# Warm-up transposes on the tensor engine at the start of setup and around the last group's tail, and an earlier Exp table load on the scalar engine

A Trainium2 kernel in raw Bass, reviewed for correctness before it was run.

## The reference

~~~python
import numpy as np
import jax
import jax.numpy as jnp
def _softmax(x, axis=-1):
    return jax.nn.softmax(x, axis=axis)
def _gelu(x):
    return jax.nn.gelu(x, approximate=True)
def _silu(x):
    return jax.nn.silu(x)
def _sigmoid(x):
    return jax.nn.sigmoid(x)
def _layernorm(x, axis=-1, eps=1e-05):
    m = jnp.mean(x, axis=axis, keepdims=True)
    v = jnp.var(x, axis=axis, keepdims=True)
    return (x - m) / jnp.sqrt(v + eps)
def _scatter_add(tgt, idx, src, axis=0):
    return tgt.at[idx].add(src)
def _segment_sum(src, seg, n):
    return jax.ops.segment_sum(src, seg, n)
kernel_name = 'mk_adj_preln_d2_adj_r2_a79ab7'
def setup_inputs(seed: int=0):
    np.random.seed(seed)
    _w = jnp.asarray
    def _rec_inputs():
        import jax
        import jax.numpy as jnp
        _gk = jax.random.key(seed)
        x = 7.22e-05 + 1 * jax.random.normal(jax.random.fold_in(_gk, 1), (16, 512, 128), jnp.float32)
        _w = (1.0 + jnp.arange(512, dtype=jnp.float32)) ** (-0.5)
        _w = _w / _w.mean()
        _pij = jnp.clip(0.00390625 * _w[:, None] * _w[None, :], 0.0, 1.0)
        _a = jax.random.uniform(jax.random.fold_in(_gk, 2), (512, 512)) < _pij
        _a = jnp.logical_or(_a, jnp.swapaxes(_a, -1, -2))
        _a = jnp.logical_or(_a, jnp.eye(512, dtype=bool))
        _af = _a.astype(jnp.float32)
        _af = _af * jax.random.uniform(jax.random.fold_in(_gk, 3), (512, 512), jnp.float32, 0.05, 0.000976562)
        adj = _af
        return (x, adj)
    x, adj = _rec_inputs()
    def _L0_gnn_setup():
        import jax, jax.numpy as jnp
        import numpy as np
        N_STEPS = 8
        SPATIAL_SCALE = 1.0
        key = jax.random.key(seed)
        ks = jax.random.split(key, 6)
        B, N, D = (32, 512, 128)
        x = jax.random.normal(ks[0], (B, N, D), dtype=jnp.float32)
        adj_mx = jax.random.uniform(ks[1], (N, N), dtype=jnp.float32) / N
        alpha_train = jnp.ones((N,), dtype=jnp.float32)
        w = jnp.eye(D, dtype=jnp.float32) + 0.01 * jax.random.normal(ks[2], (D, D), dtype=jnp.float32)
        d = jax.random.uniform(ks[3], (D,), dtype=jnp.float32)
        fc_in_w = jax.random.normal(ks[4], (D, D), dtype=jnp.float32) * (1.0 / np.sqrt(D))
        fc_in_b = jnp.zeros((D,), dtype=jnp.float32)
        return {'x': x, 'adj_mx': adj_mx, 'alpha_train': alpha_train, 'w': w, 'd': d, 'fc_in_w': fc_in_w, 'fc_in_b': fc_in_b, 'vt': 0}
    _L0_gnn_all = _L0_gnn_setup()
    _L0_gnn_in = {k: v for k, v in _L0_gnn_all.items() if k in ('alpha_train', 'w', 'd', 'fc_in_w', 'fc_in_b')}
    del _L0_gnn_all
    def _L1_gnn_setup():
        import jax, jax.numpy as jnp
        import numpy as np
        B, N, IN_DIM, OUT_DIM, H = (2, 2048, 128, 128, 4)
        HEAD_DIM = OUT_DIM // H
        EDGE_P = 0.01
        key = jax.random.key(seed)
        k1, k2, k3 = jax.random.split(key, 3)
        h = jax.random.normal(k1, (B, N, IN_DIM), dtype=jnp.float32)
        W = jax.random.normal(k2, (IN_DIM, 3 * OUT_DIM), dtype=jnp.float32) / np.sqrt(IN_DIM)
        adj = (jax.random.uniform(k3, (N, N)) < EDGE_P).astype(jnp.float32)
        adj = jnp.maximum(adj, jnp.eye(N, dtype=jnp.float32))
        return {'h': h, 'W': W, 'adj': adj}
    _L1_gnn_all = _L1_gnn_setup()
    _L1_gnn_in = {k: v for k, v in _L1_gnn_all.items() if k in ('W',)}
    del _L1_gnn_all
    return {'x': x, 'adj': adj, 'L0_gnn_alpha_train': _L0_gnn_in['alpha_train'], 'L0_gnn_w': _L0_gnn_in['w'], 'L0_gnn_d': _L0_gnn_in['d'], 'L0_gnn_fc_in_w': _L0_gnn_in['fc_in_w'], 'L0_gnn_fc_in_b': _L0_gnn_in['fc_in_b'], 'L1_gnn_W': _L1_gnn_in['W']}
def reference(x, adj, L0_gnn_alpha_train, L0_gnn_w, L0_gnn_d, L0_gnn_fc_in_w, L0_gnn_fc_in_b, L1_gnn_W):
    import jax
    import jax.numpy as jnp
    def _L0_gnn_ref(x, adj_mx, alpha_train, w, d, fc_in_w, fc_in_b, vt):
        import jax, jax.numpy as jnp
        import numpy as np
        N_STEPS = 8
        SPATIAL_SCALE = 1.0
        x0 = jax.lax.stop_gradient(x)
        h = jnp.einsum('bnd,ed->bne', x, fc_in_w) + fc_in_b
        alph = jax.nn.sigmoid(alpha_train)[:, None]
        d_clamped = jnp.clip(d, 0.0, 1.0)
        w_eff = w * d_clamped @ w.T
        dt = jnp.float32(SPATIAL_SCALE / N_STEPS)
        def euler_step(h, _):
            ax = jnp.einsum('nm,bmd->bnd', adj_mx, h)
            f = alph * 0.5 * (ax - h) + h @ w_eff - h + x0
            return (h + dt * f, None)
        h, _ = jax.lax.scan(euler_step, h, None, length=N_STEPS)
        return h
    def _L1_gnn_ref(h, W, adj):
        import jax, jax.numpy as jnp
        import numpy as np
        B, N, IN_DIM, OUT_DIM, H = (2, 2048, 128, 128, 4)
        HEAD_DIM = OUT_DIM // H
        EDGE_P = 0.01
        Bn, Nn, _ = h.shape
        qkv = h @ W
        qkv = qkv.reshape(Bn, Nn, 3, H, HEAD_DIM).transpose(2, 0, 3, 1, 4)
        q, k, v = (qkv[0], qkv[1], qkv[2])
        mask = jnp.where(adj == 0, -jnp.inf, 0.0)
        scores = jnp.einsum('bhid,bhjd->bhij', q, k) / np.sqrt(HEAD_DIM) + mask
        attn = jax.nn.softmax(scores, axis=-1)
        out = jnp.einsum('bhij,bhjd->bhid', attn, v)
        return out.transpose(0, 2, 1, 3).reshape(Bn, Nn, OUT_DIM)
    h = jnp.maximum(_layernorm(x, axis=-1), 0.0)
    x = x + _L0_gnn_ref(h, adj, L0_gnn_alpha_train, L0_gnn_w, L0_gnn_d, L0_gnn_fc_in_w, L0_gnn_fc_in_b, 0)
    h = jnp.maximum(_layernorm(x, axis=-1), 0.0)
    x = x + _L1_gnn_ref(h, L1_gnn_W, adj)
    return x
_drawn_inputs = setup_inputs
def setup_inputs(seed=0):
    import zlib
    import numpy as np
    out = dict(_drawn_inputs(seed))
    spreads = {'L0_gnn_alpha_train': (1.0, 0.2), 'L0_gnn_fc_in_b': (0.0, 0.1)}
    factors = {}
    for name, (base, spread) in spreads.items():
        noise = np.random.default_rng([zlib.crc32(name.encode()), seed]).standard_normal(out[name].shape)
        drawn = base * np.exp(spread * noise) if base else spread * noise
        out[name] = jnp.asarray(drawn.astype(out[name].dtype))
    for name, factor in factors.items():
        out[name] = (out[name] * factor).astype(out[name].dtype)
    return out
~~~

## The kernel before

This version passed the check below.

Parts that the change does not touch are left out, as marked.

~~~python
from collections import namedtuple
from contextlib import ExitStack
import concourse.bass as bass
from concourse import mybir
F32 = mybir.dt.float32
F32R = mybir.dt.float32r
ALU = mybir.AluOpType
ACT = mybir.ActivationFunctionType
B, N, D = 16, 512, 128
HEADS = 4
HD = D // HEADS
T = N // 128
GB = 4
NG = B // GB
STEPS = 8
DT = 1.0 / STEPS
NC = STEPS + 1
EPS = 1e-5
NEG = -1e30
SCALE = float(HD) ** -0.5
CW = D + 1
CREDIT = 1
LOOP_BATCHES = 2
def wait(eng, sem, value):
    if isinstance(value, int) and value <= 0:
        return
    eng.wait_ge(sem, value)
def nothing(*_):
    pass
Steps = namedtuple("Steps", "u v z y back tail", defaults=[nothing] * 6)
def settle(eng, waits_met):
    eng.sem_inc(waits_met, 1)
def batch_of(ap, b):
    return ap[b:b + 1] if isinstance(b, int) else ap[bass.ds(b, 1)]
def split3(eng, psum, pairs, first=True, last=True):
    mm = None
    for n, ((lh, ll), (rh, rl)) in enumerate(pairs):
        eng.matmul(psum, lh, rh, start=(first and n == 0), stop=False)
        eng.matmul(psum, lh, rl, start=False, stop=False)
        mm = eng.matmul(psum, ll, rh, start=False, stop=(last and n == len(pairs) - 1))
    return mm
class Norm:
    def __init__(self, sb, sem, name, eps):
        self.eps = eps
        self.stat = sb(name + "_stat", [128, T, 6], F32)
        self.mv = sb(name + "_mv", [128, T, 2], F32)
        self.std = sb(name + "_std", [128, T], F32)
        self.st_done, self.var_done, self.std_done, self.rs_done, self.norm_done = (
            sem(f"{name}_{what}") for what in ("st_done", "var_done", "std_done", "rs_done", "norm_done"))
def norm_stats(dve, nm, n, src, tiles):
    for t in tiles:
        ins = dve.bn_stats(nm.stat[:, t, :], src(t))
        if t == T - 1:
            ins.then_inc(nm.st_done, 1)
def norm_var(dve, nm, n):
    wait(dve, nm.st_done, n + 1)
    settle(dve, nm.waits_met)
    for t in range(T):
        last = dve.bn_aggr(nm.mv[:, t, :], nm.stat[:, t, :])
    last.then_inc(nm.var_done, 1)
def norm_root(act, nm, n):
    wait(act, nm.var_done, n + 1)
    act.activation(nm.std[:, :], nm.mv[:, :, 1], ACT.Sqrt, bias=nm.eps[:, 0:1]).then_inc(nm.std_done, 1)
def norm_recip(dve, nm, n):
    wait(dve, nm.std_done, n + 1)
    dve.reciprocal(nm.std[:, :], nm.std[:, :]).then_inc(nm.rs_done, 1)
    wait(dve, nm.rs_done, n + 1)
    wait(dve, nm.var_done, n + 1)
def norm_scale(dve, nm, src, dst, tiles):
    for t in tiles:
        ins = dve.tensor_scalar(dst(t), src(t), nm.mv[:, t, 0:1], nm.std[:, t:t + 1], ALU.subtract, ALU.mult)
        if t == T - 1:
            ins.then_inc(nm.norm_done, 1)
class FirstNorm:
    def __init__(self, sb, sem):
        self.x_ln = [sb(f"x_ln{i}", [128, T, D], F32) for i in range(2)]
        self.u0 = sb("u0", [128, GB, T, D], F32)
        self.u0_h = sb("u0_h", [128, GB, T, D])
        self.u0_l = sb("u0_l", [128, GB, T, D])
        eps = sb("eps", [128, 1], F32)
        self.norm = Norm(sb, sem, "ln1", eps)
        self.waits_met = self.norm.waits_met = sem("waits_met")
        self.eps_done = sem("eps_done")
        self.xl_in = [sem(f"xl_in{i}") for i in range(2)]
        self.u0_done, self.u0h_done, self.u0l_done = sem("u0_done"), sem("u0h_done"), sem("u0l_done")
        self.u_mm = sem("u_mm")
def first_norm_load(eng, ln, x, g, b):
    wait(eng, ln.norm.norm_done, GB * g + b - 1)
    eng.dma_start(ln.x_ln[b % 2][:, :, :],
                  batch_of(x, GB * g + b).rearrange("o (p t) d -> p (o t) d", t=T)).then_inc(ln.xl_in[b % 2], 16)
def first_norm_dve(dve, ln, g, b, part):
# ... lines 92 to 94 left out
    if part == 0:
        wait(dve, ln.xl_in[b % 2], 16 * (2 * g + b // 2 + 1))
        norm_stats(dve, ln.norm, n, src, range(T))
    elif part == 1:
        norm_var(dve, ln.norm, n)
    elif part == 2:
        norm_recip(dve, ln.norm, n)
        wait(dve, ln.u_mm, 3 * (n - GB) + 3)
        wait(dve, ln.u0l_done, n - GB + 1)
        norm_scale(dve, ln.norm, src, lambda t: ln.u0[:, b, t, :], range(T // 2))
    else:
        norm_scale(dve, ln.norm, src, lambda t: ln.u0[:, b, t, :], range(T // 2, T))
def first_norm_act(act, ln, g, b):
    n = GB * g + b
    wait(act, ln.norm.norm_done, n + 1)
    act.activation(ln.u0[:, b, :, :], ln.u0[:, b, :, :], ACT.Relu).then_inc(ln.u0_done, 1)
    wait(act, ln.u0_done, n + 1)
# ... lines 112 to 119 left out
def setup_block(nc, ctx, x, adj, alpha, w, d, fcw, fcb, wqkv, keep, ln):
    def sb(name, shape, dt=F32):
        return ctx.enter_context(nc.sbuf_tensor(name, shape, dt))
    def sem(name):
        return ctx.enter_context(nc.semaphore(name))
    a_nat = sb("a_nat", [128, T, N])
    alpha_sb = sb("alpha_sb", [128, T])
    s_col = sb("s_col", [128, T])
    table = sb("table", [128, 1])
    e_col = sb("e_col", [128, T])
    c_col = sb("c_col", [128, T])
# ... lines 131 to 143 left out
    c_rows = sb("c_rows", [3, 3 * D])
    ps_p = [ctx.enter_context(nc.psum_tensor(f"ps_p{i}", [128, 512], F32)) for i in range(4)]
    ps_c = ctx.enter_context(nc.psum_tensor("ps_c", [128, 3, 512], F32))
    ps_w = ctx.enter_context(nc.psum_tensor("ps_w", [128, 512], F32))
    adj_in = [sem(f"adj_in{t}") for t in range(T)]
    alpha_in, w_in, f_in, q_in = (sem(n) for n in ("alpha_in", "w_in", "f_in", "q_in"))
    exp_done, col_done, ident_done, coef_zero = (sem(n) for n in ("exp_done", "col_done", "ident_done", "coef_zero"))
    p_done, ph_done, pl_done = (sem(n) for n in ("p_done", "ph_done", "pl_done"))
    pow_mm, pow_h, pow_l = (sem(n) for n in ("pow_mm", "pow_h", "pow_l"))
    w_mm, w_done, table_in = sem("w_mm"), sem("w_done"), sem("table_in")
    coef_mm, coef_done, coef_ready = sem("coef_mm"), sem("coef_done"), sem("coef_ready")
    r_mm, r_h, r_l = sem("r_mm"), sem("r_h"), sem("r_l")
    row_mm, row_done, g_mm, g_done = (sem(n) for n in ("row_mm", "row_done", "g_mm", "g_done"))
    qw_h, qw_l, pick_done = sem("qw_h"), sem("qw_l"), sem("pick_done")
    ident = keep["ident"]
    def bank_g(t):
        return ps_c[:, t, 0:3 * D] if t < 3 else ps_p[3][:, 0:3 * D]
    block = ctx.enter_context(nc.Block())
    @block.sync
    def _(sp):
        for t in range(T):
            sp.dma_start(a_nat[:, t:t + 1, :], adj.rearrange("(p t) m -> p t m", t=T)[:, t:t + 1, :]).then_inc(adj_in[t], 16)
        sp.wait_ge(coef_zero, 2)
        sp.dma_start(coef[0][:, 1, 0:D], fcw).then_inc(f_in, 16)
        sp.dma_start(coef[0][:, 1, D:CW], fcb.rearrange("(p o) -> p o", o=1)).then_inc(f_in, 16)
        for b in range(GB):
            first_norm_load(sp, ln, x, 0, b)
            if b == 1:
                sp.dma_start(w_qkv[:, :], wqkv).then_inc(q_in, 16)
    @block.gpsimd
    def _(pool):
        pool.memset(ln.norm.eps[:, :], EPS).then_inc(ln.eps_done, 1)
        pool.memset(ident[:, :], 0.0).then_inc(ident_done, 1)
        pool.wait_ge(ident_done, 1)
        pool.affine_select(out=ident[:, :], in_=ident[:, :], compare_op=ALU.not_equal, fill=1.0,
                           base=0, pattern=[[-1, 128]], channel_multiplier=1).then_inc(ident_done, 1)
        for c in coef:
            pool.memset(c[:, :, :], 0.0).then_inc(coef_zero, 1)
        pool.memset(pick[:, :, :].bitcast(F32), 0.0).then_inc(pick_done, 1)
        pool.wait_ge(pick_done, 1)
        for j in range(2):
            pool.memset(pick[:, j, j + 1:j + 2].bitcast(F32), 1.0).then_inc(pick_done, 1)
        for t in range(T):
            pool.wait_ge(ph_done, t + 1)
            pool.tensor_tensor(p_l[:, t, :], p_nat[:, t, :], p_h[:, t, :].bitcast(F32), ALU.subtract).then_inc(pl_done, 1)
        for b in range(GB):
            first_norm_pool(pool, ln, 0, b)
    @block.scalar
    def _(act):
        act.dma_start(alpha_sb[:, :], alpha.rearrange("(p t) -> p t", t=T)).then_inc(alpha_in, 16)
        act.dma_start(w_sb[:, :], w).then_inc(w_in, 16)
        act.dma_start(d_sb[:, :], d.rearrange("(p o) -> p o", o=1)).then_inc(w_in, 16)
        act.wait_ge(ln.eps_done, 1)
        act.activation(table[:, :], ln.norm.eps[:, :], ACT.Exp).then_inc(table_in, 1)
        act.wait_ge(alpha_in, 16)
        act.activation(e_col[:, :], alpha_sb[:, :], ACT.Exp, scale=-1.0).then_inc(exp_done, 1)
        for t in range(T):
            act.wait_ge(p_done, t + 1)
            act.activation(p_h[:, t, :], p_nat[:, t, :], ACT.Copy).then_inc(ph_done, 1)
        for k in range(3):
            if k == 1:
                act.wait_ge(q_in, 16)
                act.activation(keep["wH"][:, :], w_qkv[:, :], ACT.Copy).then_inc(qw_h, 1)
            for m in range(T):
                act.wait_ge(pow_mm, k * T + m + 1)
                act.activation(keep["pH"][k][:, m, :], ps_p[m][:, :], ACT.Copy).then_inc(pow_h, 1)
                n = (k - 1) * T + m
                if n == 0:
                    act.wait_ge(ln.eps_done, 1)
                if k >= 1 and n % 2 == 0:
                    norm_root(act, ln.norm, n // 2)
                elif k >= 1:
                    first_norm_act(act, ln, 0, n // 2)
        act.wait_ge(row_mm, 2)
        act.activation(c_rows[:, :], ps_p[3][0:3, 0:3 * D], ACT.Copy).then_inc(row_done, 1)
        for j in range(3):
            act.wait_ge(r_mm, j + 1)
            act.activation(keep["rH"][:, j, :], ps_p[j][:, 0:3 * D], ACT.Copy).then_inc(r_h, 1)
        for t in range(T):
            act.wait_ge(g_mm, t + 1)
            act.activation(keep["g"][:, t, :], bank_g(t), ACT.Copy).then_inc(g_done, 1)
    @block.vector
    def _(dve):
        n_col = 0
        def col(ins):
            nonlocal n_col
            n_col += 1
            ins.then_inc(col_done, 1)
            dve.wait_ge(col_done, n_col)
        dve.wait_ge(exp_done, 1)
        col(dve.tensor_scalar(e_col[:, :], e_col[:, :], 1.0, None, ALU.add))
        col(dve.reciprocal(s_col[:, :], e_col[:, :]))
        col(dve.tensor_scalar(s_col[:, :], s_col[:, :], 0.5 * DT, None, ALU.mult))
        col(dve.tensor_scalar(c_col[:, :], s_col[:, :], -1.0, 1.0 - DT, ALU.mult, ALU.add))
        dve.wait_ge(ident_done, 2)
        for t in range(T):
            dve.wait_ge(adj_in[t], 16)
            dst = p_nat[:, t, :].rearrange("p (u q) -> p u q", u=T)
            src = a_nat[:, t, :].rearrange("p (q u) -> p u q", u=T)
            col(dve.tensor_scalar(dst, src, s_col[:, t:t + 1], None, ALU.mult))
            diag = p_nat[:, t, t * 128:(t + 1) * 128]
            dve.scalar_tensor_tensor(out=diag, in0=ident[:, :], scalar=c_col[:, t:t + 1], in1=diag,
                                     op0=ALU.mult, op1=ALU.add).then_inc(p_done, 1)
        dve.wait_ge(w_in, 32)
        col(dve.tensor_scalar(d_dt[:, :], d_sb[:, :], 0.0, 1.0, ALU.max, ALU.min))
        col(dve.tensor_scalar(d_dt[:, :], d_dt[:, :], DT, None, ALU.mult))
        dve.wait_ge(w_mm, 1)
        dve.tensor_copy(w_t[:, :], ps_w[:, 0:D])
        dve.tensor_scalar(w_td[:, :], ps_w[:, 0:D], d_dt[:, 0:1], None, ALU.mult).then_inc(w_done, 1)
        dve.wait_ge(w_mm, 2)
        dve.tensor_copy(q_sb[:, :], ps_w[:, 0:D]).then_inc(w_done, 1)
        dve.wait_ge(coef_zero, 2)
        for c in coef:
            dve.tensor_scalar(c[:, 0, 0:D], ident[:, :], DT, None, ALU.mult).then_inc(coef_ready, 1)
        dve.wait_ge(coef_ready, 2)
        dve.wait_ge(f_in, 32)
        def low(k, m):
            dve.wait_ge(pow_h, k * T + m + 1)
            dve.tensor_tensor(keep["pL"][k][:, m, :], ps_p[m][:, :], keep["pH"][k][:, m, :].bitcast(F32),
                              ALU.subtract).then_inc(pow_l, 1)
        def step(n):
            old, new = coef[n % 2], coef[(n + 1) % 2]
            if n:
                dve.wait_ge(coef_done, n)
            dve.tensor_copy(new[:, n + 2, :], old[:, n + 1, :])
            dve.wait_ge(coef_mm, n + 1)
            for s in range(1, n + 2, 3):
                k = min(3, n + 2 - s)
                last = dve.tensor_tensor(new[:, s:s + k, :],
                                         ps_c[:, (s - 1) // 3, 0:k * CW].rearrange("p (k c) -> p k c", c=CW),
                                         old[:, s - 1:s - 1 + k, :], ALU.add)
            last.then_inc(coef_done, 1)
        for m in range(T):
            low(0, m)
        for n in range(STEPS):
            if n % 2 == 0:
                first_norm_dve(dve, ln, 0, n // 2, 0)
                first_norm_dve(dve, ln, 0, n // 2, 1)
            step(n)
            low(1 + n // T, n % T)
            if n % 2:
                first_norm_dve(dve, ln, 0, n // 2, 2)
                first_norm_dve(dve, ln, 0, n // 2, 3)
        dve.wait_ge(qw_h, 1)
        dve.tensor_tensor(keep["wL"][:, :], w_qkv[:, :], keep["wH"][:, :].bitcast(F32),
                          ALU.subtract).then_inc(qw_l, 1)
        dve.wait_ge(row_mm, 1)
        dve.tensor_scalar(s_rows[:, :], ps_w[0:3, :], ident[0:3, 0:1], None, ALU.add).then_inc(row_done, 1)
        for j in range(3):
            dve.wait_ge(r_h, j + 1)
            dve.tensor_tensor(keep["rL"][:, j, :], ps_p[j][:, 0:3 * D], keep["rH"][:, j, :].bitcast(F32),
                              ALU.subtract).then_inc(r_l, 1)
    @block.tensor
    def _(pe):
        pe.wait_ge(ident_done, 2)
        pe.wait_ge(w_in, 32)
        pe.transpose(ps_w[:, 0:D], w_sb[:, :], ident[:, :]).then_inc(w_mm, 1)
        for t in range(T):
            pe.wait_ge(p_done, t + 1)
            for m in range(T):
                tr = pe.transpose(ps_p[m][:, t * 128:(t + 1) * 128], p_nat[:, t, m * 128:(m + 1) * 128], ident[:, :])
                if t == T - 1:
                    tr.then_inc(pow_mm, 1)
        pe.wait_ge(w_done, 1)
        pe.matmul(ps_w[:, 0:D], w_td[:, :], w_t[:, :], start=True, stop=True).then_inc(w_mm, 1)
        pe.wait_ge(w_done, 2)
        pe.wait_ge(f_in, 32)
        pe.wait_ge(coef_zero, 2)
        pe.wait_ge(coef_ready, 2)
        def power(k, m):
            if m == 0:
                pe.wait_ge(pow_l, k * T)
                pe.wait_ge(ph_done, T)
                pe.wait_ge(pl_done, T)
            pairs = [((p_h[:, c, m * 128:(m + 1) * 128], p_l[:, c, m * 128:(m + 1) * 128]),
                      (keep["pH"][k - 1][:, c, :], keep["pL"][k - 1][:, c, :])) for c in range(T)]
            split3(pe, ps_p[m][:, :], pairs).then_inc(pow_mm, 1)
        for n in range(STEPS):
            if n:
                pe.wait_ge(coef_done, n)
            for s in range(1, n + 2, 3):
                k = min(3, n + 2 - s)
                mm = pe.matmul(ps_c[:, (s - 1) // 3, 0:k * CW], q_sb[:, :],
                               coef[n % 2][:, s:s + k, :].rearrange("p k c -> p (k c)"), start=True, stop=True)
            mm.then_inc(coef_mm, 1)
            power(1 + n // T, n % T)
        pe.wait_ge(pick_done, 3)
        for j in range(2):
            for m in range(T):
                for part in ("pH", "pL"):
                    mm = pe.matmul(ps_w[0:3, :], pick[:, j, :], keep[part][j][:, m, :],
                                   start=(j == 0 and m == 0 and part == "pH"),
                                   stop=(j == 1 and m == T - 1 and part == "pL"))
        mm.then_inc(row_mm, 1)
        fin = coef[STEPS % 2]
        pe.wait_ge(coef_done, STEPS)
        pe.wait_ge(pow_l, 3 * T)
        for i in range(3):
            tr = pe.transpose(ps_p[3][0:3, i * D:(i + 1) * D], fin[:, 1 + 3 * i:4 + 3 * i, D], ident[:, :])
        tr.then_inc(row_mm, 1)
        for j in range(3):
            for i in range(3):
                tr = pe.transpose(ps_p[j][:, i * D:(i + 1) * D], fin[:, 1 + 3 * i + j, 0:D], ident[:, :])
            tr.then_inc(r_mm, 1)
        pe.wait_ge(row_done, 2)
        for t in range(T):
            pe.matmul(bank_g(t), s_rows[:, t * 128:(t + 1) * 128], c_rows[:, :],
                      start=True, stop=True).then_inc(g_mm, 1)
def ode_block(nc, ctx, x, adj, x1_dram, qk_dram, v_dram, keep, ln):
    def sb(name, shape, dt=F32):
        return ctx.enter_context(nc.sbuf_tensor(name, shape, dt))
    def sem(name):
        return ctx.enter_context(nc.semaphore(name))
    def bank(name):
        return ctx.enter_context(nc.psum_tensor(name, [128, 512], F32))
# ... lines 359 to 375 left out
    exp_out = sb("exp_out", [128, 1])
    ln2n = Norm(sb, sem, "ln2", ln.norm.eps)
    ps_u = [bank(f"ps_u{i}") for i in range(2)]
    ps_v = [bank(f"ps_v{i}") for i in range(2)]
    ps_z = [bank(f"ps_z{i}") for i in range(2)]
    ps_k = [bank(f"ps_k{i}") for i in range(2)]
    ident = keep["ident"]
    waits_met = ln.waits_met
    ln2n.waits_met = waits_met
# ... lines 385 to 399 left out
    BACK = [("t", 0), ("t", 1), ("q", 0), ("k", 0), ("vt", 0), ("q", 1), ("k", 1), ("vt", 1), ("v", 0), ("v", 1)]
    NB = len(BACK)
    BACK_BANKS = [*ps_k, *ps_u]
    NK = len(BACK_BANKS)
    def u_bank(b, k):
        return ps_v[0] if (b, k) == (0, 2) else ps_u[(3 * b + k) % 2]
    def has_prev(g):
        return not (isinstance(g, int) and g == 0)
# ... lines 408 to 412 left out
    SPLIT = [i for i, (kind, _) in enumerate(BACK) if kind in "tqk"]
    VT = [i for i, (kind, _) in enumerate(BACK) if kind == "vt"]
    VN = [i for i, (kind, _) in enumerate(BACK) if kind == "v"]
    def freed(i, pair):
        if i in SPLIT:
            return kl_done, len(SPLIT) * pair + SPLIT.index(i) + 1
        if i in VT:
            return vt_done, len(VT) * pair + VT.index(i) + 1
        return vn_done, len(VN) * pair + VN.index(i) + 1
    TAIL = [("t", 0), ("t", 1), ("q", 0), ("k", 0), ("vt", 0), ("t", 2), ("q", 1), ("k", 1), ("vt", 1), ("t", 3),
            ("v", 0), ("q", 2), ("k", 2), ("vt", 2), ("v", 1), ("q", 3), ("k", 3), ("vt", 3), ("v", 2), ("v", 3)]
    TAIL_BANKS = [*ps_k, *ps_u, *ps_v, *ps_z]
    LAST = NG - 1
    def tail_count(i):
        kinds = {"t": "tqk", "q": "tqk", "k": "tqk", "vt": ("vt",), "v": ("v",)}[TAIL[i][0]]
        nth = sum(kind in kinds for kind, _ in TAIL[:i + 1])
# ... lines 429 to 465 left out
    def _(sp):
# ... lines 467 to 478 left out
        def tail():
# ... lines 480 to 489 left out
            for i, (kind, c) in enumerate(TAIL):
                b = GB * LAST + c
                if kind in ("q", "k"):
                    which = 0 if kind == "q" else 1
                    wait(sp, *tail_count(i))
                    for part, src in enumerate(tail_qk(kind, c)):
                        row = 2 * which + part
                        sp.dma_start(batch_of(qk_dram, b)[:, :, row:row + 1, :].rearrange("o p s n -> p (o s n)"),
                                     src.bitcast(F32)).then_inc(tail_out, 16)
                if kind == "v":
                    wait(sp, *tail_count(i))
                    sp.dma_start(batch_of(v_dram, b).rearrange("o p n -> p (o n)"), tail_v(c)).then_inc(tail_out, 16)
        def back(g, pair, lo, hi):
            for i, (kind, c) in list(enumerate(BACK))[lo:hi]:
                b = 2 * pair + c
                if kind in ("q", "k"):
                    which = 0 if kind == "q" else 1
                    wait(sp, kl_done, len(SPLIT) * (2 * g + pair) + SPLIT.index(i) + 1)
                    if c == 0:
                        dst = batch_of(qk_dram, GB * g + b)[:, :, 2 * which:2 * which + 2, :].rearrange("o p s n -> p (o s) n")
# ... lines 510 to 550 left out
    def _(act):
# ... lines 552 to 565 left out
        def tail():
# ... lines 567 to 572 left out
            wait(act, tail_var, 1)
            act.activation(std_all[:, :], mv_all[:, :, 1], ACT.Sqrt, bias=ln2n.eps[:, 0:1]).then_inc(tail_std, 1)
            act.activation(exp_out[:, :], ln2n.eps[:, 0:1], ACT.Exp).then_inc(exp_ready, 1)
            tail_relu(0)
            for i, (kind, c) in enumerate(TAIL):
                if kind == "t" and c + 1 < GB:
                    tail_relu(c + 1)
                wait(act, k_mm, 2 * NB * LAST + i + 1)
                src = TAIL_BANKS[i % len(TAIL_BANKS)][:, :]
                if kind == "t":
                    act.activation(ht_h[c % 2][:, :], src, ACT.Copy).then_inc(kh_done, 1)
# ... lines 584 to 589 left out
        def v_step(g, b, following):
# ... lines 591 to 593 left out
            if following:
                if b:
                    first_norm_act(act, ln, g + 1, b - 1)
                norm_root(act, ln.norm, n + GB)
            wait(act, v_add, T * (n + 1))
            wait(act, z_mm, T * g)
# ... lines 600 to 632 left out
    def _(dve):
# ... lines 634 to 656 left out
        def tail():
# ... lines 658 to 673 left out
            for i, (kind, c) in enumerate(TAIL):
                if kind == "t" and c + 1 < GB:
                    tail_scale(c + 1)
                if kind in ("t", "q", "k"):
                    wait(dve, kh_done, tail_count(i)[1])
                    high, low = (ht_h[c % 2][:, :], ht_l[c % 2][:, :]) if kind == "t" else tail_qk(kind, c)
                    dve.tensor_tensor(low, TAIL_BANKS[i % len(TAIL_BANKS)][:, :], high.bitcast(F32),
                                      ALU.subtract).then_inc(kl_done, 1)
        def v_step(g, b, following):
# ... lines 683 to 708 left out
        def back(g, pair, lo, hi):
            pr = 2 * g + pair
            for i, (kind, c) in list(enumerate(BACK))[lo:hi]:
                if i not in SPLIT:
                    continue
                wait(dve, kh_done, len(SPLIT) * pr + SPLIT.index(i) + 1)
                src = BACK_BANKS[i % NK][:, :]
                if kind == "t":
# ... lines 717 to 726 left out
    def _(pe):
        def u_step(g, b, prev):
            nb = GB * g + b
            for k in range(3):
# ... lines 731 to 736 left out
                if k == 0:
                    wait(pe, u0_done, nb + 1)
                    for t in range(T):
                        mm = pe.transpose(ps[:, t * 128:(t + 1) * 128], u0[:, b, t, :], ident[:, :])
                else:
                    wait(pe, u0l_done, nb + 1)
# ... lines 743 to 758 left out
            for m in range(T):
                src = src_h[:, m, :, :].rearrange("p b d -> p (b d)")
                if t == 0:
                    high_done(m)
                pe.matmul(ps_z[t % 2][:, :], high[:, m, rows], src, start=(m == 0), stop=False)
                pe.matmul(ps_z[t % 2][:, :], low[:, m, rows], src, start=False, stop=False)
            for m in range(T):
                if t == 0:
                    low_done(m)
                mm = pe.matmul(ps_z[t % 2][:, :], high[:, m, rows], src_l[:, m, :, :].rearrange("p b d -> p (b d)"),
                               start=False, stop=(m == T - 1))
            return mm
        def z_step(g, t):
            if t < 2:
                wait(pe, x1_add, T * g - 2 + t + 1)
            else:
                wait(pe, z_add, T * g + t - 1)
            cube(g, t, v2_h, v2_l, lambda m: wait(pe, v2h_done, GB * (g + 1)),
                 lambda m: wait(pe, v2l_done, GB * (g + 1))).then_inc(z_mm, 1)
        def y_step(g, t):
            if t < 2:
                wait(pe, z_add, T * g + 2 + t + 1)
            else:
                wait(pe, x1_add, T * g + t - 1)
            cube(g, t, z_h, z_l, lambda m: wait(pe, zh_done, T * g + m + 1),
                 lambda m: wait(pe, zl_done, T * g + m + 1)).then_inc(y_mm, 1)
        def back(g, pair, lo, hi):
            pr = 2 * g + pair
            for i, (kind, c) in list(enumerate(BACK))[lo:hi]:
                ps = BACK_BANKS[i % NK]
                if i >= NK:
                    wait(pe, *freed(i - NK, pr))
                elif pair:
                    wait(pe, *freed(max(j for j in range(NB) if j % NK == i), pr - 1))
                if kind == "t":
                    b = 2 * pair + c
                    wait(pe, h2_done, GB * g + b + 1)
                    for t in range(T):
                        mm = pe.transpose(ps[:, t * 128:(t + 1) * 128], h2[:, b, t, :], ident[:, :])
                elif kind == "v":
                    wait(pe, vt_done, 2 * pr + c + 1)
                    for t in range(T):
                        mm = pe.transpose(ps[:, t * 128:(t + 1) * 128], vt[c][:, t * 128:(t + 1) * 128], ident[:, :])
                else:
                    wait(pe, kl_done, len(SPLIT) * pr + c + 1)
                    at = {"q": 0, "k": D, "vt": 2 * D}[kind]
                    mm = split3(pe, ps[:, :], [((keep["wH"][:, at:at + D], keep["wL"][:, at:at + D]),
                                                (ht_h[c][:, :], ht_l[c][:, :]))])
                mm.then_inc(k_mm, 1)
        def tail():
            for i, (kind, c) in enumerate(TAIL):
                ps = TAIL_BANKS[i % len(TAIL_BANKS)]
                if i < NK:
                    wait(pe, *freed(max(j for j in range(NB) if j % NK == i), 2 * LAST - 1))
                elif i < 6:
                    wait(pe, v_add, T * B)
                elif i < 8:
                    wait(pe, x1_add, T * NG)
                else:
                    wait(pe, *tail_count(i - len(TAIL_BANKS)))
                if kind == "t":
                    wait(pe, h2_done, GB * LAST + c + 1)
                    for t in range(T):
                        mm = pe.transpose(ps[:, t * 128:(t + 1) * 128], h2[:, c, t, :], ident[:, :])
                elif kind == "v":
                    wait(pe, *tail_count(TAIL.index(("vt", c))))
                    for t in range(T):
                        mm = pe.transpose(ps[:, t * 128:(t + 1) * 128], vt[c % 2][:, t * 128:(t + 1) * 128], ident[:, :])
                else:
                    wait(pe, *tail_count(TAIL.index(("t", c))))
                    at = {"q": 0, "k": D, "vt": 2 * D}[kind]
                    mm = split3(pe, ps[:, :], [((keep["wH"][:, at:at + D], keep["wL"][:, at:at + D]),
                                                (ht_h[c % 2][:, :], ht_l[c % 2][:, :]))])
                mm.then_inc(k_mm, 1)
        run(pe, Steps(u=u_step, v=v_step, back=back, z=z_step, y=y_step, tail=tail))
def load_qk(sp, qk_dram, keep, b, par):
    src = batch_of(qk_dram, b)
    for slot in range(4):
        for st, part in ((keep["q_st"], slot // 2), (keep["k_st"], 2 + slot % 2)):
            sp.dma_start(st[par][HD * slot:HD * (slot + 1), :, :].bitcast(F32),
                         src[:, :, part:part + 1, :].rearrange("o (h e) s n -> e (o s h) n", e=HD)).then_inc(keep["qk_in"][par], 16)
def attention_block(nc, ctx, x1_dram, qk_dram, v_dram, out, keep):
    def sb(name, shape, dt=F32):
        return ctx.enter_context(nc.sbuf_tensor(name, shape, dt))
    def sem(name):
        return ctx.enter_context(nc.semaphore(name))
    TILES = T * HEADS
    PAIRS = TILES // 2
    RING = 8
    LAG = 4
    ACT_PAIRS = [1, 3, 5, 7]
    DVE_PAIRS = [p for p in range(PAIRS) if p not in ACT_PAIRS]
    COPY_BEFORE = [6, 6, 10, 12, 14, 15, 18, 18]
    PV_AT = {5: 2, 6: 1, 7: 1, 9: 3, 10: 1, 11: 2, 12: 2, 13: 4}
    OCOPY_AT, OT_AT, FIN_AT = 13, 15, 15
    assert sum(PV_AT.values()) == HEADS * T
    PV_RANGE = [(sum(PV_AT.get(i, 0) for i in range(n)), sum(PV_AT.get(i, 0) for i in range(n + 1))) for n in range(TILES)]
    S_BANKS = 3
    S_BANK = [n % S_BANKS for n in range(TILES - 1)] + [1]
    S_BACK = [next(k for k in range(1, TILES) if S_BANK[n - k] == S_BANK[n]) for n in range(TILES)]
    mask, q_st, k_st = keep["pL"][1][:, :, :].bitcast(F32), keep["q_st"], keep["k_st"]
    s_ring = sb("s_ring", [128, RING, N])
    p_t = [sb("p_t0", [128, HEADS, T, N])]
    low = sb("low", [128, TILES])
    lsum = [sb(f"lsum{i}", [128, TILES]) for i in range(2)]
    p_t += [sb("p_t1", [128, HEADS, T, N])]
    o_t = sb("o_t", [128, N])
    o_n = [sb(f"o_n{i}", [128, T * D]) for i in range(2)]
    v_sb = [sb(f"v_sb{i}", [128, T, D]) for i in range(2)]
    x1 = [sb(f"x1_{i}", [128, T * D]) for i in range(2)]
    ps_s = [ctx.enter_context(nc.psum_tensor(f"ps_s{i}", [128, N], F32)) for i in range(S_BANKS)]
    ps_t = [ctx.enter_context(nc.psum_tensor(f"ps_t{i}", [128, 2, N], F32)) for i in range(2)]
    ps_o = ctx.enter_context(nc.psum_tensor("ps_o", [128, N], F32))
    ps_n = ps_o
    ident = keep["ident"]
    waits_met = sem("waits_met2")
    qk_in, mask_done, tail_out = keep["qk_in"], keep["mask_done"], keep["tail_out"]
    TAIL_STORED = 16 * GB * (1 + 4 + 1)
    v_in = [sem(f"v_in{i}") for i in range(2)]
    x_in = [sem(f"x_in{i}") for i in range(2)]
    s_mm, s_max, p_done, t_mm, t_act, t_dve = (sem(n) for n in ("s_mm", "s_max", "p_done", "t_mm", "t_act", "t_dve"))
    pv_mm, o_copy, o_mm, rl_done, o_div, o_add = (sem(n) for n in ("pv_mm", "o_copy", "o_mm", "rl_done", "o_div", "o_add"))
    o_out = [sem(f"o_out{i}") for i in range(2)]
    def run(eng, batch, tail, tail_stores=False):
        batch(0, 0)
# ... lines 884 to 890 left out
    def copied(p, b):
        if p in ACT_PAIRS:
            return t_act, len(ACT_PAIRS) * b + ACT_PAIRS.index(p) + 1
        return t_dve, len(DVE_PAIRS) * b + DVE_PAIRS.index(p) + 1
    def pairs_before(n, mine):
        return [(p, COPY_BEFORE[p] // TILES) for p in mine if COPY_BEFORE[p] % TILES == n]
# ... lines 897 to 948 left out
    def _(act):
        def batch(b, par, tiles=TILES):
            first = isinstance(b, int) and b == 0
            for n in range(TILES):
# ... lines 953 to 961 left out
                if tiles:
                    wait(act, s_max, TILES * b + n + 1)
                    if n == 0:
                        wait(act, o_div, CREDIT + b - 1)
                    act.activation(s_ring[:, n % RING, :], s_ring[:, n % RING, :], ACT.Exp,
                                   bias=low[:, n:n + 1], scale=-1.0, accum_out=lsum[par][:, n:n + 1]).then_inc(p_done, 1)
        act.sem_inc(o_copy, CREDIT)
# ... lines 969 to 1000 left out
    def _(pe):
        def transposes(n, b):
# ... lines 1003 to 1008 left out
            for j in range(T):
                mm = pe.transpose(ps_t[p % 2][:, n % 2, j * 128:(j + 1) * 128],
                                  s_ring[:, n % RING, j * 128:(j + 1) * 128], ident[:, :])
            mm.then_inc(t_mm, 1)
        def batch(b, par, tiles=TILES):
            first = isinstance(b, int) and b == 0
            c, cp = b - 1, 1 - par
            for n in range(TILES):
# ... lines 1017 to 1039 left out
                if n == OT_AT and not first:
                    wait(pe, o_copy, CREDIT + b)
                    for t in range(T):
                        mm = pe.transpose(ps_n[:, t * 128:(t + 1) * 128], o_t[:, t * 128:(t + 1) * 128], ident[:, :])
                    mm.then_inc(o_mm, 1)
        pe.sem_inc(s_mm, CREDIT)
# ... lines 1046 to 1048 left out
def graph_block(nc, x, adj, alpha, w, d, fcw, fcb, wqkv, out):
    x1_dram = nc.dram_tensor("x1_dram", [B, 128, T, D], F32, kind="Internal").ap()
    qk_dram = nc.dram_tensor("qk_dram", [B, 128, 4, N], F32, kind="Internal").ap()
    v_dram = nc.dram_tensor("v_dram", [B, 128, N], F32, kind="Internal").ap()
    keep = {}
    with ExitStack() as outer:
        keep["ident"] = outer.enter_context(nc.sbuf_tensor("ident", [128, 128], F32))
        keep["pH"] = [outer.enter_context(nc.sbuf_tensor(f"pH{k}", [128, T, N], F32R)) for k in range(3)]
        keep["pL"] = [outer.enter_context(nc.sbuf_tensor(f"pL{k}", [128, T, N], F32R)) for k in range(3)]
        assert HEADS == T
        keep["q_st"], keep["k_st"] = keep["pH"][0::2], keep["pL"][0::2]
        for name in ("adj_in", "mask_done", "tail_out"):
            keep[name] = outer.enter_context(nc.semaphore("att_" + name))
        keep["qk_in"] = [outer.enter_context(nc.semaphore(f"qk_in{i}")) for i in range(2)]
        with ExitStack() as kept:
            def sb(name, shape, dt=F32R):
                return kept.enter_context(nc.sbuf_tensor(name, shape, dt))
# ... lines 1066 to 1068 left out
            ln = FirstNorm(sb, lambda name: kept.enter_context(nc.semaphore(name)))
# ... lines 1070 to 1075 left out
_INS = ["x", "adj", "L0_gnn_alpha_train", "L0_gnn_w", "L0_gnn_d", "L0_gnn_fc_in_w", "L0_gnn_fc_in_b", "L1_gnn_W"]
def kernel(**inputs):
# ... lines 1078 to 1082 left out
    for name in _INS:
        a = np.ascontiguousarray(inputs[name])
        arrays[f"in_{name}"] = a
        args.append(nc.dram_tensor(f"in_{name}", a.shape, mybir.dt.from_np(a.dtype), kind="ExternalInput").ap())
    args.append(nc.dram_tensor("out_x", (B, N, D), F32, kind="ExternalOutput").ap())
# ... lines 1088 to 1091 left out
~~~

## The change

The change keeps the tensor engine busy through stretches where it would otherwise wait. A helper `keep_warm` issues throw-away transposes of the identity into a PSUM bank that is idle at that point: `ps_p[0]` while the first loads arrive, and `ps_u[1]` before the tail's first transposes and again after its last one, ahead of attention. The scalar engine also issues its first Exp, and so the table load, before it queues the loads of `w` and `d`.

~~~diff
--- before.py
+++ after.py
@@ -19,8 +19,9 @@
 NEG = -1e30
 SCALE = float(HD) ** -0.5
 CW = D + 1
 CREDIT = 1
+WARM_START, WARM_NORM, WARM_END = 20, 48, 16
 LOOP_BATCHES = 2
 def wait(eng, sem, value):
     if isinstance(value, int) and value <= 0:
         return
@@ -31,8 +32,11 @@
 def settle(eng, waits_met):
     eng.sem_inc(waits_met, 1)
 def batch_of(ap, b):
     return ap[b:b + 1] if isinstance(b, int) else ap[bass.ds(b, 1)]
+def keep_warm(pe, bank, ident, count):
+    for _ in range(count):
+        pe.transpose(bank[:, 0:128], ident[:, :], ident[:, :])
 def split3(eng, psum, pairs, first=True, last=True):
     mm = None
     for n, ((lh, ll), (rh, rl)) in enumerate(pairs):
         eng.matmul(psum, lh, rh, start=(first and n == 0), stop=False)
@@ -190,12 +194,12 @@
             first_norm_pool(pool, ln, 0, b)
     @block.scalar
     def _(act):
         act.dma_start(alpha_sb[:, :], alpha.rearrange("(p t) -> p t", t=T)).then_inc(alpha_in, 16)
+        act.wait_ge(ln.eps_done, 1)
+        act.activation(table[:, :], ln.norm.eps[:, :], ACT.Exp).then_inc(table_in, 1)
         act.dma_start(w_sb[:, :], w).then_inc(w_in, 16)
         act.dma_start(d_sb[:, :], d.rearrange("(p o) -> p o", o=1)).then_inc(w_in, 16)
-        act.wait_ge(ln.eps_done, 1)
-        act.activation(table[:, :], ln.norm.eps[:, :], ACT.Exp).then_inc(table_in, 1)
         act.wait_ge(alpha_in, 16)
         act.activation(e_col[:, :], alpha_sb[:, :], ACT.Exp, scale=-1.0).then_inc(exp_done, 1)
         for t in range(T):
             act.wait_ge(p_done, t + 1)
@@ -295,8 +299,9 @@
                               ALU.subtract).then_inc(r_l, 1)
     @block.tensor
     def _(pe):
         pe.wait_ge(ident_done, 2)
+        keep_warm(pe, ps_p[0], ident, WARM_START)
         pe.wait_ge(w_in, 32)
         pe.transpose(ps_w[:, 0:D], w_sb[:, :], ident[:, :]).then_inc(w_mm, 1)
         for t in range(T):
             pe.wait_ge(p_done, t + 1)
@@ -805,8 +810,9 @@
                     mm = split3(pe, ps[:, :], [((keep["wH"][:, at:at + D], keep["wL"][:, at:at + D]),
                                                 (ht_h[c][:, :], ht_l[c][:, :]))])
                 mm.then_inc(k_mm, 1)
         def tail():
+            keep_warm(pe, ps_u[1], ident, WARM_NORM)
             for i, (kind, c) in enumerate(TAIL):
                 ps = TAIL_BANKS[i % len(TAIL_BANKS)]
                 if i < NK:
                     wait(pe, *freed(max(j for j in range(NB) if j % NK == i), 2 * LAST - 1))
@@ -829,8 +835,10 @@
                     at = {"q": 0, "k": D, "vt": 2 * D}[kind]
                     mm = split3(pe, ps[:, :], [((keep["wH"][:, at:at + D], keep["wL"][:, at:at + D]),
                                                 (ht_h[c % 2][:, :], ht_l[c % 2][:, :]))])
                 mm.then_inc(k_mm, 1)
+            wait(pe, *tail_count(TAIL_BANKS.index(ps_u[1]) + len(TAIL_BANKS)))
+            keep_warm(pe, ps_u[1], ident, WARM_END)
         run(pe, Steps(u=u_step, v=v_step, back=back, z=z_step, y=y_step, tail=tail))
 def load_qk(sp, qk_dram, keep, b, par):
     src = batch_of(qk_dram, b)
     for slot in range(4):
~~~

## The check

The check is the build for the chip, then a run in the instruction-level simulator with its race detector on. The run must end, and the outputs must be finite and agree with the reference within bounds. The ways it can end:

A. it passes
B. a data race: two accesses to the same memory (SBUF, PSUM or DRAM) that nothing orders, a PSUM bank conflict among them
C. a semaphore race: a wait that different increments can meet, or an increment or clear that is not ordered with a wait and can change what the wait sees
D. deadlock or hang: instructions wait on each other for ever, whether the build finds the cycle, the simulator stops, or the run times out
E. NaN or inf turns up in an output or on the way
F. wrong values: finite, but they differ from the reference by more than the check allows
G. a read of memory that was never written or still holds another tile's data, or an access out of bounds
H. the build refuses the kernel: no space, an operand or instruction that the hardware rules do not allow, or a check of the builder such as low-precision accumulation
I. the chip stops the program with an error

## The review, before the run

**Setup warm-up, `ps_p[0]`.** The 20 transposes follow `pe.wait_ge(ident_done, 2)`, so `ident` is complete. Nothing else touches `ps_p[0]` until PE's own adjacency transposes. Its first readers wait on `pow_mm`, which is raised after those. PE writes land in issue order. Safe.

**Scalar reorder.** `eps_done` comes from gpsimd's first instruction, which waits on nothing, so no cycle appears. `w_in` still receives 32, and nothing waits on `table_in`. Safe.

**Warm-up at tail entry, `ps_u[1]`.** It now runs before the loop's `freed(...)` waits, so earlier orderings must cover it.
- `ps_u[1]` is `BACK_BANKS[3]`, and its last user in `back` is item 7, `("vt", 1)`. For pair 5, `freed(7, 5)` is `vt_done >= 12`.
- PE has already waited for exactly that: `("v", 1)` of pair 5 does `wait(pe, vt_done, 2 * pr + c + 1)`, which is 12.
- Group 3's `u_step` reads of the bank should precede its v matmuls. `z_step` then waits `v2h_done` and `v2l_done` at 16, and PE passes that before the tail. The order of steps in `run` is not shown, but this looks closed.

**Warm-up at tail exit, `ps_u[1]`.** This place deserves the least trust. The guard is `wait(pe, *tail_count(TAIL_BANKS.index(ps_u[1]) + len(TAIL_BANKS)))`.
- `TAIL_BANKS` is k0, k1, u0, u1, v0, v1, z0, z1, so the index is 3 and the guard is `tail_count(11)`.
- `TAIL` has 20 entries, 10 on each line. The bank of item i is `i % 8`, so `ps_u[1]` is used by items 3, 11 **and 19**.
- Item 11 is `("q", 2)`. Item 19 is `("v", 3)`, the last entry.
- The guard therefore waits for the reader of the second of three uses. It adds no ordering at all: before writing item 19, PE already executed `wait(pe, *tail_count(i - len(TAIL_BANKS)))` with i = 19, which is the same `tail_count(11)`.

The exit therefore runs as follows:
1. PE writes the four transposes of batch 15's `vt` into `ps_u[1]` and raises `k_mm`.
2. The scalar engine waits `k_mm >= 2 * NB * LAST + 20`, which is 80, and takes `src = TAIL_BANKS[19 % 8]`. This is the evacuation that sync later stores to `v_dram`.
3. PE meets the already satisfied guard and writes 16 identity transposes into `ps_u[1][:, 0:128]`.

Nothing orders step 3 after the read in step 2. The wait needed is `tail_count(19)`, the completion of `("v", 3)`. The accesses overlap in bytes, and they also share a bank and all four quadrants. The Trainium skill's PSUM page says two engines in the same bank and quadrant at once raise a collision error and readers get wrong data.

The timing is adverse as well. The reader starts only once `k_mm` arrives, while PE goes straight into the warm-up. Columns 0–127 of batch 15's v could become identity values. The race detector should report the unordered PE write against the read first.

**Other checks.**
- `list.index` finds the same handle object, so 3 is the plausible result.
- The warm transposes raise no semaphore, so no count changes and no wait can hang.
- fp32 transposes through `ident` into fp32 PSUM already occur, so the build has nothing new to refuse.
- `ident` is never rewritten after setup.
- No new read touches unwritten memory, and identity values are finite.

Chances: A 3%, B 91%, C 1%, D 1%, E 0.5%, F 2%, G 0.5%, H 0.5%, I 0.5%.

Forecast: B.

## The result

The version failed with a data race.

~~~text
PsumBankConflict: PSUM bank conflict (core 0): Activation READ(ps_u1) and the earlier PE WRITE(ps_u1) both use PSUM bank 1, partitions 0-31, and nothing orders them: the earlier instruction is PE instruction #1925 and engine Activation is only synchronized with PE instructions through #1909. Two engines may not access one 2048-byte PSUM bank within the same 32-partition quadrant at the same time, reads included and whether or not their bytes overlap (here partitions 0-127 on PE and 0-127 on Activation): the bank is one single-ported RAM per partition and the hardware does not arbitrate. On trn2 the NEFF runs to completion and NRT reports TRAINIUM_NC_ERROR_TYPE_PSUM_COLLISION (NRT_EXEC_COMPLETED_WITH_ERR, code 1004), a colliding read can return corrupted data and a colliding Activation or DVE write is mostly dropped; measured for every pairing of a PE write, an Activation read or write and a DVE read or write in one block, clean across quadrants and across banks. Order the two with a semaphore wait, or put them on different banks. (neuron-cc's scheduler fences such pairs, in a pass concourse does not run; Tile serializes the accesses to each PSUM bank.)
Prior Instruction I-4520 :  PE Matmult out=[dt.float32@ps_u1_set:[[512, 128], [1, 128]]] in=[dt.float32@ident_set:[[128, 128], [1, 128]], dt.float32@ident_set:[[128, 128], [1, 128]]] start_tensor_calc=True stop_tensor_calc=True is_transpose=True tile_size=(128, 128) tile_position=(0, 0) 
Current Instruction I-1779 : ACT Activation wait:S[k_mm]>=80 out=[dt.float32@h2_set+1536:[[2048, 128], [1, 512]]] in=[dt.float32@ps_u1_set:[[512, 128], [1, 512]], 0, 1, 0] func=ActivationFunctionType.Copy  update:S[vn_done]++1
~~~

## The repair

A later version passed the same check. Against the failing version:

~~~diff
--- before.py
+++ after.py
@@ -805,19 +805,19 @@
                     for t in range(T):
                         mm = pe.transpose(ps[:, t * 128:(t + 1) * 128], vt[c][:, t * 128:(t + 1) * 128], ident[:, :])
                 else:
                     wait(pe, kl_done, len(SPLIT) * pr + c + 1)
                     at = {"q": 0, "k": D, "vt": 2 * D}[kind]
                     mm = split3(pe, ps[:, :], [((keep["wH"][:, at:at + D], keep["wL"][:, at:at + D]),
                                                 (ht_h[c][:, :], ht_l[c][:, :]))])
                 mm.then_inc(k_mm, 1)
         def tail():
-            keep_warm(pe, ps_u[1], ident, WARM_NORM)
+            keep_warm(pe, ps_v[0], ident, WARM_NORM)
             for i, (kind, c) in enumerate(TAIL):
                 ps = TAIL_BANKS[i % len(TAIL_BANKS)]
                 if i < NK:
                     wait(pe, *freed(max(j for j in range(NB) if j % NK == i), 2 * LAST - 1))
                 elif i < 6:
                     wait(pe, v_add, T * B)
                 elif i < 8:
                     wait(pe, x1_add, T * NG)
                 else:
@@ -830,20 +830,20 @@
                     wait(pe, *tail_count(TAIL.index(("vt", c))))
                     for t in range(T):
                         mm = pe.transpose(ps[:, t * 128:(t + 1) * 128], vt[c % 2][:, t * 128:(t + 1) * 128], ident[:, :])
                 else:
                     wait(pe, *tail_count(TAIL.index(("t", c))))
                     at = {"q": 0, "k": D, "vt": 2 * D}[kind]
                     mm = split3(pe, ps[:, :], [((keep["wH"][:, at:at + D], keep["wL"][:, at:at + D]),
                                                 (ht_h[c % 2][:, :], ht_l[c % 2][:, :]))])
                 mm.then_inc(k_mm, 1)
-            wait(pe, *tail_count(TAIL_BANKS.index(ps_u[1]) + len(TAIL_BANKS)))
-            keep_warm(pe, ps_u[1], ident, WARM_END)
+            wait(pe, *tail_count(TAIL_BANKS.index(ps_v[0]) + len(TAIL_BANKS)))
+            keep_warm(pe, ps_v[0], ident, WARM_END)
         run(pe, Steps(u=u_step, v=v_step, back=back, z=z_step, y=y_step, tail=tail))
 def load_qk(sp, qk_dram, keep, b, par):
     src = batch_of(qk_dram, b)
     for slot in range(4):
         for st, part in ((keep["q_st"], slot // 2), (keep["k_st"], 2 + slot % 2)):
             sp.dma_start(st[par][HD * slot:HD * (slot + 1), :, :].bitcast(F32),
                          src[:, :, part:part + 1, :].rearrange("o (h e) s n -> e (o s h) n", e=HD)).then_inc(keep["qk_in"][par], 16)
 def attention_block(nc, ctx, x1_dram, qk_dram, v_dram, out, keep):
     def sb(name, shape, dt=F32):
~~~

## Which parts matter

Each of these was run through the same check:

- only the part of the repair at lines 814 to 814 (from `keep_warm(pe, ps_u[1], ident, WARM_NORM)`) of the failing version: failed with a data race, as before
- only the part of the repair at lines 839 to 840 (from `wait(pe, *tail_count(TAIL_BANKS.index(ps_u[1]) + len(TAIL_BANKS)))`) of the failing version: passed the check

## Why

The fault is in the last two lines added to PE's `tail()`:

`wait(pe, *tail_count(TAIL_BANKS.index(ps_u[1]) + len(TAIL_BANKS)))`
`keep_warm(pe, ps_u[1], ident, WARM_END)`

`TAIL_BANKS` is `[*ps_k, *ps_u, *ps_v, *ps_z]`, eight banks, and `ps_u[1]` stands at index 3. `TAIL` has 20 entries and entry i uses bank i % 8. So `ps_u[1]` serves entries 3, 11 and 19. The guard computes 3 + 8 = 11 and waits for the reader of entry 11, `("q", 2)`. Entry 19, `("v", 3)`, uses the bank again.

The guard also adds no ordering. Before writing entry 19, PE had already run `wait(pe, *tail_count(i - len(TAIL_BANKS)))` with i = 19, which is `tail_count(11)`.

The order of events is:
1. PE writes the four transposes of entry 19 into `ps_u[1]`. The last one raises `k_mm` to 2 * 10 * 3 + 20 = 80.
2. PE passes the guard at once and issues 16 identity transposes into columns 0–127 of `ps_u[1]`.
3. The scalar engine, held against PE only by `k_mm`, reads all 512 columns of `ps_u[1]`.

Nothing orders 2 and 3. The message agrees in each detail. The reader carries `wait:S[k_mm]>=80`, reads `ps_u1` and updates `vn_done`. The writer is a transpose with `ident` as both inputs. PE instruction #1925 lies 16 past #1909, the last one the reader is synchronized with, and `WARM_END` is 16. That fits #1909 being the last transpose of entry 19, which raises `k_mm` to 80, and #1925 the last warm-up. The bytes overlap as well as the bank.

The part runs decide which lines of the repair matter. Changing only lines 839 to 840 passes. Changing only line 814, the entry warm-up, fails as before. The move of `WARM_NORM` to `ps_v[0]` therefore has nothing to do with this failure, and the entry warm-up on `ps_u[1]` was accepted by the check.

Lines 839 to 840 cure the fault rather than silence the check. `ps_v[0]` stands at index 4, so it serves entries 4 and 12 only, since entry 20 does not exist. The same formula now gives 12, the last use, `("k", 2)`. The vector engine raises `kl_done` for that entry after its own read of the bank, and before that it waits on `kh_done` from the scalar engine. The guard's counter lies in lines left out, but sync uses the same `tail_count` for q and k entries as proof that both halves are ready.

Keeping `ps_u[1]` and waiting for `tail_count(19)` should also order the accesses (not run). It would hold the warm-up back until the last evacuation ends.

The evidence does not settle whether any output value was wrong in the failing run. The report is of missing order, not of a value. It also does not show whether moving `WARM_NORM` has a benefit.

## On a chip

It could do harm on a chip: the Trainium skill's PSUM page says a PE write and a scalar-engine read of one bank and quadrant at the same time are not arbitrated, that the run ends with a collision error (status 1004) and that the reader mostly gets wrong data. Even without an exact collision, the code lets the identity overwrite columns 0–127 of batch 15's last result before the scalar engine has copied it. Whether the two meet in a given run depends on timing, which no chip run above shows.

## The review in hindsight

The review was right in letter and cause. The deciding step was to list every use of the bank, "items 3, 11 **and 19**", in place of trusting that index plus eight names the last one. It then noticed that PE had already passed the same `tail_count(11)` before writing entry 19, so the guard was empty. The `k_mm` count of 80 and the 16 unordered transposes match the tool's message.

It also cleared the entry warm-up on `ps_u[1]`, by counting `vt_done` to 12 for pair 5 and, with less certainty because `run` is not shown, by following group 3's waits. The run that changed only lines 839 to 840 left that warm-up in place and passed, which agrees. No real flaw shows.

## What to carry to other kernels

When filler work borrows a bank from a rotation, list every entry that uses the bank and check that the wait covers every reader of the last one, and that earlier waits cover the rest. A formula such as index plus ring length names the last use only for some banks: here it was right for `ps_v[0]` and wrong for `ps_u[1]`, because 20 entries over 8 banks give the first four banks a third turn. Where a semaphore only counts up, a wait for a value that the same engine has already waited for adds no order. Writes whose result nobody reads still need ordering, since they can overwrite or collide with a reader of the same bank.
